# A change to a kernel

A Trainium2 kernel in raw Bass. Each change is traced through the code before it is run; then its result is given, and at the end why.

## The inputs

From the reference program:

~~~python
kernel_name = 'mk_recurrent_d1_jaxref_r8_f6554f'
_drawn_inputs = setup_inputs
def setup_inputs(seed: int=0):
    np.random.seed(seed)
    _w = jnp.asarray
    def _L0_attn_setup():
        import jax, jax.numpy as jnp
        import numpy as np
        B, L, D = (2, 256, 256)
        H, G, E = (16, 4, 128)
        KV = H // G
        OUT = D
        key = jax.random.key(seed)
        ks = jax.random.split(key, 12)
        s_in = 1.0 / np.sqrt(D)
        s_o = 1.0 / np.sqrt(H * E)
        return {'x': jax.random.normal(ks[0], (B, L, D), jnp.float32), 'Wq': jax.random.normal(ks[1], (D, H * E), jnp.float32) * s_in, 'bq': jnp.zeros((H * E,), jnp.float32), 'Wk': jax.random.normal(ks[2], (D, KV * E), jnp.float32) * s_in, 'bk': jnp.zeros((KV * E,), jnp.float32), 'Wv': jax.random.normal(ks[3], (D, KV * E), jnp.float32) * s_in, 'bv': jnp.zeros((KV * E,), jnp.float32), 'Wo': jax.random.normal(ks[4], (H * E, OUT), jnp.float32) * s_o, 'bo': jnp.zeros((OUT,), jnp.float32), 'gamma': jnp.ones((OUT,), jnp.float32), 'beta': jnp.zeros((OUT,), jnp.float32)}
    _L0_attn_in = _L0_attn_setup()
    def _L0_ffn_setup():
        import jax, jax.numpy as jnp
        import numpy as np
        HIDDEN = 256
        INTER = 1024
        BATCH, LOCAL_SEQ = (2, 512)
        key = jax.random.key(seed)
        k1, k2, k3 = jax.random.split(key, 3)
        h_shard = jax.random.normal(k1, (BATCH, LOCAL_SEQ, HIDDEN), dtype=jnp.float32)
        w_gate_up = jax.random.normal(k2, (2 * INTER, HIDDEN), dtype=jnp.float32) * 0.02
        w_down = jax.random.normal(k3, (HIDDEN, INTER), dtype=jnp.float32) * 0.02
        return {'h_shard': h_shard, 'w_gate_up': w_gate_up, 'w_down': w_down}
    _L0_ffn_in = _L0_ffn_setup()
    _d = {'L0_attn_x': _L0_attn_in['x'], 'L0_attn_Wq': _L0_attn_in['Wq'], 'L0_attn_bq': _L0_attn_in['bq'], 'L0_attn_Wk': _L0_attn_in['Wk'], 'L0_attn_bk': _L0_attn_in['bk'], 'L0_attn_Wv': _L0_attn_in['Wv'], 'L0_attn_bv': _L0_attn_in['bv'], 'L0_attn_Wo': _L0_attn_in['Wo'], 'L0_attn_bo': _L0_attn_in['bo'], 'L0_attn_gamma': _L0_attn_in['gamma'], 'L0_attn_beta': _L0_attn_in['beta'], 'L0_ffn_w_gate_up': _L0_ffn_in['w_gate_up'], 'L0_ffn_w_down': _L0_ffn_in['w_down']}
    _x0 = _d['L0_attn_x']
    _d['L0_attn_x'] = jax.random.normal(jax.random.fold_in(jax.random.key(seed), 1), (4, 512, 256), dtype=_x0.dtype)
    del _x0
    return _d
def setup_inputs(seed=0):
    import zlib
    import numpy as np
    out = dict(_drawn_inputs(seed))
    spreads = {'L0_attn_bq': (0.0, 0.8),
     'L0_attn_bk': (0.0, 0.8),
     'L0_attn_bv': (0.0, 0.8),
     'L0_attn_bo': (0.0, 0.8),
     'L0_attn_gamma': (1.0, 0.6),
     'L0_attn_beta': (0.0, 0.8)}
    factors = {'L0_attn_Wq': 8.0,
     'L0_attn_Wk': 8.0,
     'L0_attn_Wv': 8.0,
     'L0_attn_Wo': 8.0,
     'L0_ffn_w_gate_up': 2.798}
    for name, (base, spread) in spreads.items():
        noise = np.random.default_rng([zlib.crc32(name.encode()), seed]).standard_normal(out[name].shape)
        drawn = base * np.exp(spread * noise) if base else spread * noise
        out[name] = jnp.asarray(drawn.astype(out[name].dtype))
    for name, factor in factors.items():
        out[name] = (out[name] * factor).astype(out[name].dtype)
    return out
~~~

## The kernel

This version passes the check below. Parts that the changes do not touch are left out, as marked.

~~~python
import math
from contextlib import ExitStack
import numpy as np
import concourse.bass as bass
from concourse import mybir
F32 = mybir.dt.float32
F32R = mybir.dt.float32r
ALU = mybir.AluOpType
ACT = mybir.ActivationFunctionType
P = 128
B, L, D = 4, 512, 256
H, KV, E = 16, 4, 128
G = H // KV
F = 1024
DC = D // P
FC = F // P
T = L // P
EPS = 1e-5
SCALE = 1.0 / math.sqrt(E)
MASK = -1e9 / SCALE
# ... lines 21 to 27 stand in the diff
t2.0 V o t2.1 Q0 p2.0 W t2.2 Q1 p2.1 Q2 p2.2
t1.0 Q3 o S3.0 t1.1 p1.0 S3.1 p1.1 S3.2
t0.0 S3.3 o S2.0 S2.1 p0.0 S2.2 S2.3
# ... lines 31 to 36 stand in the diff
PAIRS = KV * PAIRS_OF_KV
SCORES_ALL = UNITS * G
def kv_of(u):
    return u // T
def tile_of(u):
    return T - 1 - u % T
def segment(kv, last=False, text=SEGMENT):
    unit = None
    for word in text.split():
        kind, rest = word[0], word[1:]
        if kind in "KVWQS" and last:
            continue
        of = kv + 1 if kind in "KVWQS" else kv
        kind = kind.lower()
        if kind == "q":
            yield kind, of, int(rest)
        elif kind in "kvw":
            yield kind, of
        elif kind == "o":
            if unit:
                yield kind, unit - 1
        else:
            t, i = map(int, rest.split("."))
            u = of * T + T - 1 - t
            if kind == "t":
                unit = u
            yield kind, u, i
    if last:
        yield "o", unit
def proj_index(step):
# ... lines 67 to 91 stand in the diff
        return stack.enter_context(nc.sbuf_tensor(name, shape, dt))
    def pb(name, shape, stack=ctx):
        return stack.enter_context(nc.psum_tensor(name, shape, F32))
    def sem(name):
        return ctx.enter_context(nc.semaphore(name))
    def pair(name, shape, stack=ctx):
        return [sb(f"{name}_{part}", shape, F32R, stack) for part in ("hi", "lo")]
    def f32(ap):
        return ap.bitcast(F32)
    x_v = x.rearrange("b (t p) d -> b p t d", p=P)
    out_v = out.rearrange("b (t p) d -> b p t d", p=P)
    g_v = g_scratch.rearrange("b (t p) d -> b p t d", p=P)
    wq_s = pair("wq", [P, DC, H * E])
    wk_s = pair("wk", [P, DC, KV * E])
    wv_s = pair("wv", [P, DC, KV * E])
    wo_s = pair("wo", [P, H, D])
    xnT = pair("xnT", [P, DC, B * L])
    norm = sb("norm", [P, B * T, 2])
    bias = sb("bias", [P, H + 2 * KV])
# ... lines 111 to 131 stand in the diff
    kT = pair("kT", [P, L])
    vT = sb("vT", [P, L])
    v_s = [pair(f"v{i}", [P, T, E]) for i in range(2)]
    probs = [sb(f"probs{t}", [P, G, (t + 1) * P]) for t in range(T)]
    pT = [pair(f"pT{i}", [P, G * P]) for i in range(2)]
    cT = pair("cT", [P, G * P])
    y = sb("y", [P, T, D])
    least = sb("least", [P, UNITS, G])
    total = sb("total", [P, UNITS, G])
    inv = sb("inv", [P, UNITS, G])
    x_b = sb("x_b", [P, T, D])
    g_b = sb("g_b", [P, T, D])
    xn_b = sb("xn_b", [P, T, D])
    res = sb("res", [P, T, D])
    stats3 = sb("stats3", [P, T, 6])
    mv3 = sb("mv3", [P, T, 2])
    ve3 = sb("ve3", [P, T])
    rstd3 = sb("rstd3", [P, T])
# ... lines 150 to 156 stand in the diff
    proj_ps = [down_ps[:, 0, :], down_ps[:, 1, :]]
# ... lines 158 to 166 stand in the diff
        sem("gate_done"), sem("up_done"), sem("gate_silu"), sem("hid_made"), sem("hid_hi"), sem("hid_split"))
    down_done, g_made, g_stored = sem("down_done"), sem("g_made"), sem("g_stored")
    g_free = sem("g_free")
    proj_done, proj_hi, proj_split = sem("proj_done"), sem("proj_hi"), sem("proj_split")
    scores_done, masked, exp_done, inv_made, probs_made = (
        sem("scores_done"), sem("masked"), sem("exp_done"), sem("inv_made"), sem("probs_made"))
    probsT_done, probsT_hi, probsT_split = sem("probsT_done"), sem("probsT_hi"), sem("probsT_split")
    ctx_done, ctx_hi, ctx_split = sem("ctx_done"), sem("ctx_hi"), sem("ctx_split")
    y_done, y_added = sem("y_done"), sem("y_added")
    x_b_in, g_b_in, xn_b_made, gelu_done, res_made = (
        sem("x_b_in"), sem("g_b_in"), sem("xn_b_made"), sem("gelu_done"), sem("res_made"))
# ... lines 178 to 184 stand in the diff
    wk_v = wk.rearrange("(c p) n -> p c n", p=P)
    wv_v = wv.rearrange("(c p) n -> p c n", p=P)
    wo_v = wo.rearrange("(h p) n -> p h n", p=P)
    half = F // 2
    pieces = []
    def gate_up_cols(w, lo, c):
        return w[:, c, :].rearrange("p (g n) -> p g n", g=2)[:, :, lo:lo + half]
    for lo in (0, half):
# ... lines 193 to 199 stand in the diff
        pieces.append([(wq_v[:, c:c + 1, :], (0, H * E, 1), [w[:, c:c + 1, :] for w in wq_s])])
    for i in range(2):
# ... lines 202 to 209 stand in the diff
    def parts():
        n = 0
        for k, piece in enumerate(pieces):
            for _, at, dst in piece:
# ... lines 214 to 221 stand in the diff
        def load_piece(k):
# ... lines 223 to 232 stand in the diff
        load_piece(1)
# ... lines 234 to 247 stand in the diff
            sp.dma_start(g_v[b], g_out[:]).then_inc(g_stored, 16)
            sp.wait_ge(g_stored, 16 * b + 16)
            sp.sem_inc(g_free, 1)
        sp.wait_ge(down_done, B)
# ... lines 252 to 272 stand in the diff
            pool.wait_ge(gelu_done, b + 1)
            pool.wait_ge(xn_b_made, b + 1)
# ... lines 275 to 281 stand in the diff
            for i, (other, op) in enumerate(((over_tiles(gamma_row), ALU.mult), (over_tiles(beta_row), ALU.add),
                                             (g_b[:], ALU.mult))):
                nc.gpsimd.tensor_tensor(res[:], res[:], other, op).then_inc(pool_chain, 1)
                pool.wait_ge(pool_chain, b * 3 + 2 + i)
            nc.gpsimd.tensor_tensor(res[:], res[:], x_b[:], ALU.add).then_inc(out_made, 1)
        def steps(b, order, ends=()):
            done = 0
            for step in order:
                if step[0] == "s":
                    _, u, g = step
                    pool.wait_ge(inv_made, b * SCORES_ALL + u * G + g + 1)
                    p = probs[tile_of(u)][:, g, :]
                    nc.gpsimd.tensor_tensor(p, p, inv[:, u % UNITS, g:g + 1].to_broadcast([P, (tile_of(u) + 1) * P]),
                                            ALU.mult).then_inc(probs_made, 1)
                    done += 1
                for at, work in ends:
                    if step[0] == "s" and done == at:
                        work(b)
        steps(0, segment(-1, text=AHEAD))
        steps(0, segment(0))
        with pool.Fori(0, B - 1) as b:
            for kv in range(1, KV):
                steps(b, segment(kv))
# ... lines 305 to 342 stand in the diff
                    act.wait_ge(proj_done, b * PROJ_ALL + n + 1)
                    if step[0] == "k":
                        nc.scalar.activation(kT[0][:], proj_ps[n % 2], ACT.Identity,
                                             bias=bias[:, H + kv:H + kv + 1]).then_inc(proj_hi, 1)
                    elif step[0] == "q":
                        h = step[2] * KV + kv
                        nc.scalar.activation(qT[step[2]][0][:], proj_ps[n % 2], ACT.Identity,
                                             bias=bias[:, h:h + 1]).then_inc(proj_hi, 1)
                    else:
                        nc.scalar.activation(v_s[kv % 2][0][:].rearrange("p t e -> p (t e)"), proj_ps[n % 2],
                                             ACT.Copy).then_inc(proj_hi, 1)
                elif step[0] == "s":
                    _, u, g = step
                    p = probs[tile_of(u)][:, g, :]
                    act.wait_ge(masked, b * SCORES_ALL + u * G + g + 1)
                    nc.scalar.activation(p, p, ACT.Exp, bias=least[:, u % UNITS, g:g + 1], scale=-1.0,
                                         accum_out=total[:, u % UNITS, g:g + 1]).then_inc(exp_done, 1)
                elif step[0] == "t":
                    r = pair_index(*step[1:])
                    act.wait_ge(probsT_done, b * PAIRS + r + 1)
                    nc.scalar.activation(pT[r % 2][0][:], probsT_ps[r % 2], ACT.Copy).then_inc(probsT_hi, 1)
                elif step[0] == "p" and step[2] == tile_of(step[1]):
                    act.wait_ge(ctx_done, b * UNITS + step[1] + 1)
# ... lines 366 to 428 stand in the diff
                dve.wait_ge(probsT_hi, b * PAIRS + r + 1)
                hi, lo = pT[r % 2]
                nc.vector.tensor_tensor(lo[:], probsT_ps[r % 2], f32(hi[:]), ALU.subtract).then_inc(probsT_split, 1)
            elif step[0] in "kwq":
                n = proj_index(step)
                kv = step[1] % KV
                taken = n - (step[1] + (step[0] != "k")) + 1
                dve.wait_ge(proj_hi, b * (PROJ_ALL - KV) + taken)
                if step[0] == "w":
                    hi, lo = (w[:].rearrange("p t e -> p (t e)") for w in v_s[kv % 2])
                    nc.vector.tensor_tensor(lo, proj_ps[n % 2], f32(hi), ALU.subtract).then_inc(proj_split, 1)
                else:
                    h = H + kv if step[0] == "k" else step[2] * KV + kv
                    hi, lo = kT if step[0] == "k" else qT[step[2]]
                    nc.vector.scalar_tensor_tensor(lo[:], proj_ps[n % 2], bias[:, h:h + 1], f32(hi[:]),
                                                   ALU.add, ALU.subtract).then_inc(proj_split, 1)
            else:
                dve.wait_ge(ctx_hi, b * UNITS + step[1] + 1)
                hi, lo = cT
                nc.vector.tensor_tensor(lo[:], ctx_ps, f32(hi[:]), ALU.subtract).then_inc(ctx_split, 1)
        def xn_again(b):
            dve.wait_ge(x_b_in, 16 * b + 16)
            for t in range(T):
                at = norm[:, bass.ds(b * T + t, 1), :]
                last = nc.vector.tensor_scalar(xn_b[:, t, :], x_b[:, t, :], at[:, 0, 0:1], at[:, 0, 1:2],
                                               ALU.subtract, ALU.mult)
            last.then_inc(xn_b_made, 1)
        def statistics(b):
            dve.wait_ge(res_made, b + 1)
            for t in range(T):
                last = nc.vector.bn_stats(stats3[:, t, :], res[:, t, :])
            last.then_inc(stats3_done, 1)
            dve.wait_ge(stats3_done, b + 1)
            nc.vector.memset(ve3[:], EPS)
            for t in range(T):
                last = nc.vector.bn_aggr(mv3[:, t, :], stats3[:, t, :])
            last.then_inc(aggr3_done, 1)
            dve.wait_ge(aggr3_done, b + 1)
            nc.vector.tensor_tensor(ve3[:], mv3[:, :, 1], ve3[:], ALU.add).then_inc(var3_made, 1)
        def norm_again(b):
            dve.wait_ge(rstd3_made, b + 1)
            for t in range(T):
# ... lines 471 to 476 stand in the diff
                    _, u, g = step
                    t = tile_of(u)
                    n = u * G + g
                    dve.wait_ge(scores_done, b * SCORES_ALL + n + 1)
                    nc.vector.memset(total[:, u % UNITS, g:g + 1], 0.0)
                    nc.vector.tensor_tensor_reduce(
                        out=probs[t][:, g, :], in0=scores_ps[n % 2][:, 0:(t + 1) * P],
                        in1=mask[:, (T - 1 - t) * P:], scale=-SCALE, scalar=BIG, op0=ALU.add, op1=ALU.min,
                        accum_out=least[:, u % UNITS, g:g + 1]).then_inc(masked, 1)
                elif step[0] == "inv":
                    _, u, g = step
                    dve.wait_ge(exp_done, b * SCORES_ALL + u * G + g + 1)
                    nc.vector.reciprocal(inv[:, u % UNITS, g:g + 1], total[:, u % UNITS, g:g + 1]).then_inc(inv_made, 1)
                elif step[0] == "low":
                    low_part(step[1], b)
                elif step[0] == "v":
# ... lines 493 to 495 left out
                    nc.vector.tensor_scalar(vT[:], proj_ps[n % 2], bias[:, h:h + 1], None,
                                            ALU.add).then_inc(proj_split, 1)
                else:
                    u = step[1]
                    t = tile_of(u)
                    dve.wait_ge(y_done, b * UNITS + u + 1)
                    base = bo_row if kv_of(u) % KV == 0 else y[:, t, :]
                    nc.vector.tensor_tensor(y[:, t, :], y_ps, base, ALU.add).then_inc(y_added, 1)
                for at, work in ends:
                    if step == at:
                        work(b)
        def low_of(kv, *step):
            return "low", (step[0], kv, *step[1:])
        steps(0, segment(-1, text=AHEAD))
        steps(0, segment(0))
        with dve.Fori(0, B - 1) as b:
# ... lines 512 to 521 stand in the diff
            for i, (a, c) in enumerate(PASSES):
# ... lines 523 to 564 stand in the diff
            if n >= 2:
                pe.wait_ge(proj_split, b * PROJ_ALL + n - 1)
            if kind == "w":
                pe.wait_ge(proj_split, b * PROJ_ALL + proj_index(("v", kv)) + 1)
                for j in range(T):
                    last = nc.tensor.transpose(proj_ps[n % 2][:, j * P:(j + 1) * P], vT[:, j * P:(j + 1) * P], ident[:])
            else:
                w_s = {"k": wk_s, "v": wv_s, "q": wq_s}[kind]
                at = (step[2] * KV + kv % KV if kind == "q" else kv % KV) * E
                row = b + kv // KV
                for c in range(DC):
                    last = product(proj_ps[n % 2], [w[:, c, at:at + E] for w in w_s],
                                   [w[:, c, bass.ds(row * L, L)] for w in xnT], c == 0, c == DC - 1)
            last.then_inc(proj_done, 1)
# ... lines 579 to 587 left out
        def transposes(b, u, j):
# ... lines 589 to 593 left out
            for g in range(G):
                last = nc.tensor.transpose(probsT_ps[r % 2][:, g * P:(g + 1) * P],
                                           probs[tile_of(u)][:, g, j * P:(j + 1) * P], ident[:])
            last.then_inc(probsT_done, 1)
        def values(b, u, j):
            r = pair_index(u, j)
            pe.wait_ge(probsT_split, b * PAIRS + r + 1)
            if j == 0:
                pe.wait_ge(proj_split, b * PROJ_ALL + proj_index(("w", kv_of(u))) + 1)
                if u:
                    pe.wait_ge(ctx_split, b * UNITS + u)
            last = product(ctx_ps, [w[:, j, :] for w in v_s[kv_of(u) % 2]], [w[:] for w in pT[r % 2]],
                           j == 0, j == tile_of(u))
            if j == tile_of(u):
                last.then_inc(ctx_done, 1)
        def output(b, u):
            pe.wait_ge(ctx_split, b * UNITS + u + 1)
            if u:
                pe.wait_ge(y_added, b * UNITS + u)
            for g in range(G):
                last = product(y_ps, [w[:, g * P:(g + 1) * P] for w in cT], [w[:, g * KV + kv_of(u) % KV, :] for w in wo_s],
# ... lines 615 to 620 stand in the diff
                if step[0] in "kvwq":
                    project(b, step)
                elif step[0] == "s":
                    scores(b, *step[1:])
                elif step[0] == "t":
                    transposes(b, *step[1:])
                elif step[0] == "p":
                    values(b, *step[1:])
                else:
                    output(b, step[1])
# ... lines 631 to 636 left out
        for kv in range(1, KV):
# ... lines 638 to 670 left out
~~~

## The check

Each version is built for the chip and then run in the instruction-level simulator with its race detector on. The run must end, and the outputs must be finite and agree with the reference within bounds. A version can fail by a data race, a semaphore race, a deadlock, NaN or inf, wrong values, a read of memory that it has not written, or a refusal by the build. The simulator fills memory that was never written with NaN and refuses most reads of bytes that still belong to an earlier tile.

## Change 1, to the kernel above

~~~diff
--- before.py
+++ after.py
@@ -21,7 +21,8 @@
 BIG = 3.0e38
 PASSES = ((0, 1), (1, 0), (0, 0))
 PIECE = 2048
-INVERSE_LAG = 2
+EXP_LAG = (2, 2, 2, 2)
+INVERSE_LAG = (3, 3, 3, 3)
 RAW_SLOTS = 2
 SEGMENT = """
 t3.0 s1.0 o t3.1 s1.1 p3.0 s1.2 t3.2 s1.3 p3.1 s0.0 s0.1 t3.3 s0.2 p3.2 s0.3 K p3.3
@@ -31,6 +32,7 @@
 """
 AHEAD = "K V Q0 W Q1 Q2 Q3 S3.0 S3.1 S3.2 S3.3 S2.0 S2.1 S2.2 S2.3"
 UNITS = KV * T
+LAST = (KV - 1) * T
 PROJ_OF_KV = 3 + G
 PROJ_ALL = KV * PROJ_OF_KV
 PAIRS_OF_KV = T * (T + 1) // 2
@@ -67,25 +69,30 @@
     return step[1] * PROJ_OF_KV + ["k", "v", "q0", "w", "q1", "q2", "q3"].index(step[0] + "".join(map(str, step[2:])))
 def pair_index(u, j):
     return kv_of(u) * PAIRS_OF_KV + sum(tile + 1 for tile in range(tile_of(u) + 1, T)) + j
+def behind(steps, lag, i):
+    for j, x in enumerate(steps[:i]):
+        if x[0] == "s":
+            turn = min(j + lag[tile_of(x[1])], len(steps))
+            if turn == i:
+                yield x
+def scalar_steps(steps):
+    steps = list(steps)
+    for i in range(len(steps) + 1):
+        yield from behind(steps, EXP_LAG, i)
+        if i < len(steps) and steps[i][0] != "s":
+            yield steps[i]
 def vector_steps(steps):
     steps = list(steps)
-    order = []
-    for i, step in enumerate(steps):
-        before = [x for x in steps[max(0, i - INVERSE_LAG):i + 1] if x[0] == "s"]
+    for i in range(len(steps) + 1):
+        step = steps[i] if i < len(steps) else ("end",)
         if step[0] == "s":
-            order.append(("masked", *step[1:]))
-        takes_low = [x for x in steps[max(0, i - 1):i] if x[0] in "kwqt" or x[0] == "p" and x[2] == tile_of(x[1])]
-        order += [("low", x) for x in takes_low]
-        if i >= INVERSE_LAG and steps[i - INVERSE_LAG][0] == "s":
-            order.append(("inv", *steps[i - INVERSE_LAG][1:]))
-        if step[0] in "vo":
-            order.append(step)
-        assert step[0] != "t" or ("s", step[1], G - 1) not in before
-    tail = steps[-INVERSE_LAG:]
-    if tail[-1][0] in "kwqt" or tail[-1][0] == "p":
-        order.append(("low", tail[-1]))
-    order += [("inv", *x[1:]) for x in tail if x[0] == "s"]
-    return order
+            yield "masked", *step[1:]
+        before = steps[i - 1] if i else ("start",)
+        if before[0] in ("k", "w", "q", "t") or before[0] == "p" and before[2] == tile_of(before[1]):
+            yield "low", before
+        yield from (("inv", *x[1:]) for x in behind(steps, INVERSE_LAG, i))
+        if step[0] in ("v", "o"):
+            yield step
 def build(nc, x, wq, wk, wv, wo, wgu, wd, bqkv, rows, ident_in, mask_in, g_scratch, out):
     ctx = ExitStack()
     def sb(name, shape, dt=F32, stack=ctx):
@@ -111,21 +118,22 @@
     rowc = sb("rowc", [P, 3, D])
     ident = sb("ident", [P, P])
     mask = sb("mask", [P, L])
-    neghalf = sb("neghalf", [P, B * T])
+    neghalf = sb("neghalf", [P, T])
+    warm = sb("warm", [P, 1])
     bo_row, gamma_row, beta_row = (rowc[:, i, :] for i in range(3))
     early = ExitStack()
     wgu_s = pair("wgu", [P, DC, 2 * F], early)
     wd_s = pair("wd", [P, FC, D], early)
     raw = [sb(f"raw{i}", [P, PIECE], F32, early) for i in range(RAW_SLOTS)]
     first = ExitStack()
-    x_all = sb("x_all", [P, B, T, D], F32, first)
     xn = sb("xn", [P, 2, T, D], F32, first)
+    x_row = [sb(f"x_row{b}", [P, T, D], F32, first) for b in range(B)]
     stats1 = sb("stats1", [P, B * T, 6], F32, first)
     ve1 = sb("ve1", [P, B * T], F32, first)
     first.close()
+    hidT = [pair(f"hidT{i}", [P, L], early) for i in range(2)]
     gate = sb("gate", [P, 2, L], F32, early)
     hid = sb("hid", [P, 2, L], F32, early)
-    hidT = [pair(f"hidT{i}", [P, L], early) for i in range(2)]
     g_out = sb("g_out", [P, T, D], F32, early)
     early.close()
     qT = [pair(f"qT{g}", [P, L]) for g in range(G)]
@@ -150,7 +158,8 @@
     bank = [pb(f"bank{i}", [P, 4, P]) for i in range(4)]
     down_ps = pb("down_ps", [P, T, L])
     flat = [b[:].rearrange("p a n -> p (a n)") for b in bank]
-    xT_ps = [flat[0:2], flat[2:4]]
+    xT_ps = [flat[0:2], flat[2:4],
+             [down_ps[:, 0, :], down_ps[:, 1, :]], [down_ps[:, 2, :], down_ps[:, 3, :]]]
     gate_ps, up_ps = flat[0:2], flat[2:4]
     scores_ps = flat[0:2]
     probsT_ps = flat[2:4]
@@ -158,9 +167,11 @@
     ctx_ps = down_ps[:, 2, :]
     y_ps = down_ps[:, 3, 0:D]
     x_in = [sem(f"x_in{b}") for b in range(B)]
-    const_in = sem("const_in")
+    ident_loaded, const_in = sem("ident_loaded"), sem("const_in")
     raw_in = [sem(f"raw_in{i}") for i in range(RAW_SLOTS)]
-    ffn_hi, ffn_split, attn_hi, attn_split = sem("ffn_hi"), sem("ffn_split"), sem("attn_hi"), sem("attn_split")
+    attn_in = [sem(f"attn_in{i}") for i in range(RAW_SLOTS)]
+    ffn_hi, ffn_split_dve, ffn_split_pool = sem("ffn_hi"), sem("ffn_split_dve"), sem("ffn_split_pool")
+    attn_hi, attn_split = sem("attn_hi"), sem("attn_split")
     stats_done, aggr_done, var_made, rstd_made = sem("stats_done"), sem("aggr_done"), sem("var_made"), sem("rstd_made")
     xn_made, xT_done, xT_hi, xT_split = sem("xn_made"), sem("xT_done"), sem("xT_hi"), sem("xT_split")
     gate_done, up_done, gate_silu, hid_made, hid_hi, hid_split = (
@@ -178,7 +189,10 @@
     stats3_done, aggr3_done, var3_made, rstd3_made, z_made, out_made, out_stored, pool_chain = (
         sem("stats3_done"), sem("aggr3_done"), sem("var3_made"), sem("rstd3_made"), sem("z_made"),
         sem("out_made"), sem("out_stored"), sem("pool_chain"))
-    consts_set = sem("consts_set")
+    table_warm = sem("table_warm")
+    tile_gelu, tile_var, tile_root, tile_normed, tile_chain_pool, tile_chain_dve, tile_out_pool, tile_out_dve, tile_scaled = (
+        sem("tile_gelu"), sem("tile_var"), sem("tile_root"), sem("tile_normed"), sem("tile_chain_pool"),
+        sem("tile_chain_dve"), sem("tile_out_pool"), sem("tile_out_dve"), sem("tile_scaled"))
     wgu_v = wgu.rearrange("(c p) (g n) -> p c g n", p=P, g=2)
     wd_v = wd.rearrange("(c p) n -> p c n", p=P)
     wq_v = wq.rearrange("(c p) n -> p c n", p=P)
@@ -193,7 +207,8 @@
         pieces.append([(wgu_v[:, c, :, lo:lo + half], (c * 2 * half, 2 * half, 2),
                         [gate_up_cols(w, lo, c) for w in wgu_s]) for c in range(DC)])
         if lo == 0:
-            pieces.append([(wd_v, (0, FC * D, FC), [w[:, :, :] for w in wd_s])])
+            pieces.append([(wd_v[:, i:i + FC // 2, :], (i * D, FC // 2 * D, FC // 2),
+                            [w[:, i:i + FC // 2, :] for w in wd_s]) for i in (0, FC // 2)])
     pieces.append([(wk_v, (0, DC * KV * E, DC), [w[:, :, :] for w in wk_s]),
                    (wv_v, (DC * KV * E, DC * KV * E, DC), [w[:, :, :] for w in wv_s])])
     for c in range(DC):
@@ -202,8 +217,11 @@
         hs = slice(i * H // 2, (i + 1) * H // 2)
         pieces.append([(wo_v[:, hs, :], (0, H // 2 * D, H // 2), [w[:, hs, :] for w in wo_s])])
     FFN_PIECES = 3
+    DVE_PARTS = (0, 4, 5)
+    POOL_PARTS = (1, 2, 3)
     FFN_PARTS = sum(len(p) for p in pieces[:FFN_PIECES])
     ALL_PARTS = sum(len(p) for p in pieces)
+    POOL_TILE = 2
     def raw_view(k, at):
         start, width, n = at
         return raw[k % RAW_SLOTS][:, start:start + width].rearrange("p (a n) -> p a n", a=n)
@@ -214,8 +232,9 @@
                 yield n, k, at, dst
                 n += 1
     def landed(eng, k):
-        eng.wait_ge(raw_in[k % RAW_SLOTS], 16 * len(pieces[k]) + 16 * sum(
-            len(pieces[i]) for i in range(k % RAW_SLOTS, k, RAW_SLOTS)))
+        loaded, start = (raw_in, 0) if k < FFN_PIECES else (attn_in, FFN_PIECES)
+        eng.wait_ge(loaded[k % RAW_SLOTS], 16 * sum(
+            len(pieces[i]) for i in range(start, k + 1) if i % RAW_SLOTS == k % RAW_SLOTS))
     block = ctx.enter_context(nc.Block())
     @block.sync
     def _(sp):
@@ -223,10 +242,10 @@
             for src, at, _ in pieces[k]:
                 sp.dma_start(raw_view(k, at), src).then_inc(raw_in[k % RAW_SLOTS], 16)
         def load_tokens(b):
-            sp.dma_start(x_all[:, b], x_v[b]).then_inc(x_in[b], 16)
+            sp.dma_start(x_row[b][:], x_v[b]).then_inc(x_in[b], 16)
         load_tokens(0)
         load_tokens(1)
-        sp.dma_start(ident[:], ident_in).then_inc(const_in, 16)
+        sp.dma_start(ident[:], ident_in).then_inc(ident_loaded, 16)
         load_piece(0)
         load_tokens(2)
         load_tokens(3)
@@ -234,14 +253,9 @@
         sp.dma_start(mask[:], mask_in).then_inc(const_in, 16)
         sp.dma_start(bias[:], bqkv).then_inc(const_in, 16)
         sp.dma_start(rowc[:], rows).then_inc(const_in, 16)
-        done_parts = 0
-        for k in range(RAW_SLOTS, len(pieces)):
-            done_parts += len(pieces[k - RAW_SLOTS])
-            if k - RAW_SLOTS < FFN_PIECES:
-                sp.wait_ge(ffn_split, done_parts)
-            else:
-                sp.wait_ge(attn_split, done_parts - FFN_PARTS)
-            load_piece(k)
+        sp.wait_ge(ffn_split_dve, 1)
+        sp.wait_ge(ffn_split_pool, 1)
+        load_piece(2)
         sp.sem_inc(g_free, 1)
         for b in range(B):
             sp.wait_ge(g_made, b + 1)
@@ -252,21 +266,56 @@
         for b in range(B):
             sp.dma_start(x_b[:], x_v[b]).then_inc(x_b_in, 16)
             sp.dma_start(g_b[:], g_v[b]).then_inc(g_b_in, 16)
-            sp.wait_ge(out_made, b + 1)
-            sp.dma_start(out_v[b], res[:]).then_inc(out_stored, 16)
-            sp.wait_ge(out_stored, 16 * b + 16)
+            if b < B - 1:
+                sp.wait_ge(out_made, b + 1)
+                sp.dma_start(out_v[b], res[:]).then_inc(out_stored, 16)
+                sp.wait_ge(out_stored, 16 * b + 16)
+        for i, t in enumerate(reversed(range(T))):
+            if t == POOL_TILE:
+                sp.wait_ge(tile_out_pool, 1)
+            else:
+                sp.wait_ge(tile_out_dve, i + 1 - (t < POOL_TILE))
+            sp.dma_start(out_v[B - 1][:, t, :], res[:, t, :]).then_inc(out_stored, 16)
+        sp.wait_ge(out_stored, 16 * (B - 1 + T))
     @block.gpsimd
     def _(pool):
         nc.gpsimd.memset(neghalf[:], -0.5).then_inc(pool_chain, 1)
         pool.wait_ge(pool_chain, 1)
-        pool.wait_ge(var_made, 1)
-        nc.gpsimd.tensor_tensor(norm[:, :, 1], ve1[:], neghalf[:], ALU.pow).then_inc(rstd_made, 1)
+        def root1(b):
+            pool.wait_ge(var_made, b + 1)
+            nc.gpsimd.tensor_tensor(norm[:, b * T:(b + 1) * T, 1], ve1[:, b * T:(b + 1) * T], neghalf[:],
+                                    ALU.pow).then_inc(rstd_made, 1)
+        def ffn_low(part):
+            for n, k, at, (hi, lo) in parts():
+                if n == part:
+                    pool.wait_ge(ffn_hi, n + 1)
+                    nc.gpsimd.tensor_tensor(lo, raw_view(k, at), f32(hi), ALU.subtract).then_inc(ffn_split_pool, 1)
+        root1(0)
+        root1(1)
+        ffn_low(POOL_PARTS[0])
+        root1(2)
+        root1(3)
+        for part in POOL_PARTS[1:]:
+            ffn_low(part)
+        def load_piece(k):
+            for src, at, _ in pieces[k]:
+                pool.dma_start(raw_view(k, at), src).then_inc(attn_in[k % RAW_SLOTS], 16)
+        pool.wait_ge(ffn_split_pool, len(POOL_PARTS))
+        load_piece(FFN_PIECES)
+        pool.wait_ge(ffn_split_dve, len(DVE_PARTS))
+        load_piece(FFN_PIECES + 1)
+        done_parts = FFN_PARTS
         for n, k, at, (hi, lo) in parts():
             if k >= FFN_PIECES:
                 landed(pool, k)
                 nc.gpsimd.tensor_copy(hi, raw_view(k, at)).then_inc(attn_hi, 1)
                 pool.wait_ge(attn_hi, n - FFN_PARTS + 1)
                 nc.gpsimd.tensor_tensor(lo, raw_view(k, at), f32(hi), ALU.subtract).then_inc(attn_split, 1)
+                if n + 1 == done_parts + len(pieces[k]):
+                    done_parts = n + 1
+                    if k + RAW_SLOTS < len(pieces):
+                        pool.wait_ge(attn_split, done_parts - FFN_PARTS)
+                        load_piece(k + RAW_SLOTS)
         def over_tiles(row):
             return row.rearrange("p (a n) -> p a n", a=1).to_broadcast([P, T, D])
         def residual(b):
@@ -275,7 +324,7 @@
             nc.gpsimd.tensor_tensor(res[:], res[:], xn_b[:], ALU.add).then_inc(res_made, 1)
         def root(b):
             pool.wait_ge(var3_made, b + 1)
-            nc.gpsimd.tensor_tensor(rstd3[:], ve3[:], neghalf[:, 0:T], ALU.pow).then_inc(rstd3_made, 1)
+            nc.gpsimd.tensor_tensor(rstd3[:], ve3[:], neghalf[:], ALU.pow).then_inc(rstd3_made, 1)
         def output(b):
             pool.wait_ge(z_made, b + 1)
             pool.wait_ge(g_b_in, 16 * b + 16)
@@ -305,38 +354,72 @@
             steps(b, segment(KV), ((G, residual), (2 * G, root), (2 * G, output)))
         for kv in range(1, KV):
             steps(B - 1, segment(kv, last=kv == KV - 1))
-        for work in (residual, root, output):
-            work(B - 1)
+        for i, t in enumerate(reversed(range(T))):
+            if t == 0:
+                at = (slice(None), POOL_TILE)
+                pool.wait_ge(tile_normed, 1)
+                pool.wait_ge(g_b_in, 16 * B)
+                for n, (other, op) in enumerate(((gamma_row, ALU.mult), (beta_row, ALU.add), (g_b[at], ALU.mult))):
+                    nc.gpsimd.tensor_tensor(res[at], res[at], other, op).then_inc(tile_chain_pool, 1)
+                    pool.wait_ge(tile_chain_pool, n + 1)
+                nc.gpsimd.tensor_tensor(res[at], res[at], x_b[at], ALU.add).then_inc(tile_out_pool, 1)
+            pool.wait_ge(tile_var, i + 1)
+            nc.gpsimd.tensor_tensor(rstd3[:, t:t + 1], ve3[:, t:t + 1], neghalf[:, 0:1], ALU.pow).then_inc(tile_root, 1)
     @block.scalar
     def _(act):
-        def weight_hi(piece):
+        def ffn_high(*which):
             for n, k, at, (hi, lo) in parts():
-                if k == piece:
+                if n in which:
                     landed(act, k)
                     nc.scalar.activation(hi, raw_view(k, at), ACT.Copy).then_inc(ffn_hi, 1)
-        for b in range(B):
+        def xT_high(b):
             for c in range(DC):
                 act.wait_ge(xT_done, b * DC + c + 1)
-                nc.scalar.activation(xnT[0][:, c, b * L:(b + 1) * L], xT_ps[b % 2][c], ACT.Copy).then_inc(xT_hi, 1)
-            if b == 1:
-                weight_hi(0)
-        weight_hi(1)
-        weight_hi(2)
-        with act.Fori(0, B) as b:
-            for c in range(FC):
-                act.wait_ge(gate_done, b * FC + c + 1)
-                nc.scalar.activation(gate[:, c % 2], gate_ps[c % 2], ACT.Silu).then_inc(gate_silu, 1)
-                act.wait_ge(hid_made, b * FC + c + 1)
-                nc.scalar.activation(hidT[c % 2][0][:], hid[:, c % 2], ACT.Copy).then_inc(hid_hi, 1)
+                nc.scalar.activation(xnT[0][:, c, b * L:(b + 1) * L], xT_ps[b][c], ACT.Copy).then_inc(xT_hi, 1)
+        def gate_part(b, c):
+            act.wait_ge(gate_done, b * FC + c + 1)
+            nc.scalar.activation(gate[:, c % 2], gate_ps[c % 2], ACT.Silu).then_inc(gate_silu, 1)
+        def hid_high(b, c):
+            act.wait_ge(hid_made, b * FC + c + 1)
+            nc.scalar.activation(hidT[c % 2][0][:], hid[:, c % 2], ACT.Copy).then_inc(hid_hi, 1)
+        def silu_out(b):
             act.wait_ge(g_free, b + 1)
             act.wait_ge(down_done, b + 1)
             nc.scalar.activation(g_out[:], down_ps[:, :, 0:D], ACT.Silu).then_inc(g_made, 1)
+        act.wait_ge(table_warm, 1)
+        nc.scalar.activation(warm[:], warm[:], ACT.Silu).then_inc(table_warm, 1)
+        ffn_high(0, 1)
+        xT_high(0)
+        xT_high(1)
+        gate_part(0, 0)
+        ffn_high(2, 3)
+        xT_high(2)
+        xT_high(3)
+        hid_high(0, 0)
+        for c in range(1, FC):
+            gate_part(0, c)
+            hid_high(0, c)
+            if c == 1:
+                ffn_high(4, 5)
+        with act.Fori(1, B) as b:
+            gate_part(b, 0)
+            silu_out(b - 1)
+            for c in range(FC):
+                if c:
+                    gate_part(b, c)
+                hid_high(b, c)
+        silu_out(B - 1)
         def gelu(b):
             act.wait_ge(x_b_in, 16 * b + 16)
             act.wait_ge(y_added, b * UNITS + UNITS)
             nc.scalar.activation(res[:], y[:], ACT.Gelu).then_inc(gelu_done, 1)
-        def steps(b, order, gelu_behind=None):
-            for step in order:
+        def tile_gelu_of(u):
+            act.wait_ge(x_b_in, 16 * B)
+            act.wait_ge(y_added, (B - 1) * UNITS + u + 1)
+            t = tile_of(u)
+            nc.scalar.activation(res[:, t, :], y[:, t, :], ACT.Gelu).then_inc(tile_gelu, 1)
+        def steps(b, order, gelu_behind=None, tiles_behind=None):
+            for step in scalar_steps(order):
                 if step[0] in "kwq":
                     n = proj_index(step)
                     kv = step[1] % KV
@@ -366,63 +449,84 @@
                     nc.scalar.activation(cT[0][:], ctx_ps, ACT.Copy).then_inc(ctx_hi, 1)
                 if step == gelu_behind:
                     gelu(b)
+                if tiles_behind and step in tiles_behind:
+                    tile_gelu_of(tiles_behind[step])
         steps(0, segment(-1, text=AHEAD))
         steps(0, segment(0))
         with act.Fori(0, B - 1) as b:
             for kv in range(1, KV):
                 steps(b, segment(kv))
             steps(b, segment(KV), gelu_behind=("t", KV * T, 1))
-        for kv in range(1, KV):
-            steps(B - 1, segment(kv, last=kv == KV - 1))
-        gelu(B - 1)
+        for kv in range(1, KV - 1):
+            steps(B - 1, segment(kv))
+        steps(B - 1, segment(KV - 1, last=True), tiles_behind={
+            ("t", LAST + 2, 0): LAST, ("p", LAST + 2, 1): LAST + 1, ("t", LAST + 3, 0): LAST + 2})
+        tile_gelu_of(LAST + 3)
     @block.vector
     def _(dve):
-        for b in range(B):
+        nc.vector.memset(warm[:], 0.0).then_inc(table_warm, 1)
+        def mean_and_variance(b):
             dve.wait_ge(x_in[b], 16)
             for t in range(T):
-                last = nc.vector.bn_stats(stats1[:, b * T + t, :], x_all[:, b, t, :])
-        last.then_inc(stats_done, 1)
-        dve.wait_ge(stats_done, 1)
-        for t in range(B * T):
-            last = nc.vector.bn_aggr(norm[:, t, :], stats1[:, t, :])
-        last.then_inc(aggr_done, 1)
-        dve.wait_ge(aggr_done, 1)
-        nc.vector.tensor_scalar(ve1[:], norm[:, :, 1], EPS, None, ALU.add).then_inc(var_made, 1)
-        dve.wait_ge(rstd_made, 1)
+                last = nc.vector.bn_stats(stats1[:, b * T + t, :], x_row[b][:, t, :])
+            last.then_inc(stats_done, 1)
+            dve.wait_ge(stats_done, b + 1)
+            for t in range(b * T, (b + 1) * T):
+                last = nc.vector.bn_aggr(norm[:, t, :], stats1[:, t, :])
+            last.then_inc(aggr_done, 1)
+            dve.wait_ge(aggr_done, b + 1)
+            nc.vector.tensor_scalar(ve1[:, b * T:(b + 1) * T], norm[:, b * T:(b + 1) * T, 1], EPS, None,
+                                    ALU.add).then_inc(var_made, 1)
         def normalise(b):
+            dve.wait_ge(rstd_made, b + 1)
+            if b >= 2:
+                dve.wait_ge(xT_done, (b - 1) * DC)
             for t in range(T):
-                last = nc.vector.tensor_scalar(xn[:, b % 2, t, :], x_all[:, b, t, :], norm[:, b * T + t, 0:1],
+                last = nc.vector.tensor_scalar(xn[:, b % 2, t, :], x_row[b][:, t, :], norm[:, b * T + t, 0:1],
                                                norm[:, b * T + t, 1:2], ALU.subtract, ALU.mult)
             last.then_inc(xn_made, 1)
         def xT_low(b):
             for c in range(DC):
                 dve.wait_ge(xT_hi, b * DC + c + 1)
                 part = [w[:, c, b * L:(b + 1) * L] for w in xnT]
-                nc.vector.tensor_tensor(part[1], xT_ps[b % 2][c], f32(part[0]), ALU.subtract).then_inc(xT_split, 1)
-        def weight_low(piece):
+                nc.vector.tensor_tensor(part[1], xT_ps[b][c], f32(part[0]), ALU.subtract).then_inc(xT_split, 1)
+        def ffn_low(*which):
             for n, k, at, (hi, lo) in parts():
-                if k == piece:
+                if n in which:
                     dve.wait_ge(ffn_hi, n + 1)
-                    nc.vector.tensor_tensor(lo, raw_view(k, at), f32(hi), ALU.subtract).then_inc(ffn_split, 1)
+                    nc.vector.tensor_tensor(lo, raw_view(k, at), f32(hi), ALU.subtract).then_inc(ffn_split_dve, 1)
+        def hid_part(b, c):
+            dve.wait_ge(up_done, b * FC + c + 1)
+            dve.wait_ge(gate_silu, b * FC + c + 1)
+            nc.vector.tensor_tensor(hid[:, c % 2], gate[:, c % 2], up_ps[c % 2], ALU.mult).then_inc(hid_made, 1)
+        def hid_low(b, c):
+            dve.wait_ge(hid_hi, b * FC + c + 1)
+            nc.vector.tensor_tensor(hidT[c % 2][1][:], hid[:, c % 2], f32(hidT[c % 2][0][:]),
+                                    ALU.subtract).then_inc(hid_split, 1)
+        mean_and_variance(0)
+        mean_and_variance(1)
         normalise(0)
         normalise(1)
         xT_low(0)
+        ffn_low(DVE_PARTS[0])
+        xT_low(1)
+        mean_and_variance(2)
+        mean_and_variance(3)
         normalise(2)
-        xT_low(1)
         normalise(3)
-        weight_low(0)
+        hid_part(0, 0)
         xT_low(2)
         xT_low(3)
-        weight_low(1)
-        weight_low(2)
-        with dve.Fori(0, B) as b:
+        hid_low(0, 0)
+        for c in range(1, FC):
+            hid_part(0, c)
+            hid_low(0, c)
+            if c == 1:
+                ffn_low(*DVE_PARTS[1:])
+        with dve.Fori(1, B) as b:
             for c in range(FC):
-                dve.wait_ge(up_done, b * FC + c + 1)
-                dve.wait_ge(gate_silu, b * FC + c + 1)
-                nc.vector.tensor_tensor(hid[:, c % 2], gate[:, c % 2], up_ps[c % 2], ALU.mult).then_inc(hid_made, 1)
-                dve.wait_ge(hid_hi, b * FC + c + 1)
-                nc.vector.tensor_tensor(hidT[c % 2][1][:], hid[:, c % 2], f32(hidT[c % 2][0][:]),
-                                        ALU.subtract).then_inc(hid_split, 1)
+                hid_part(b, c)
+                hid_low(b, c)
         def low_part(step, b):
             if step[0] == "t":
                 r = pair_index(*step[1:])
@@ -471,6 +575,33 @@
                 last = nc.vector.tensor_scalar(res[:, t, :], res[:, t, :], mv3[:, t, 0:1], rstd3[:, t:t + 1],
                                                ALU.subtract, ALU.mult)
             last.then_inc(z_made, 1)
+        def tile_statistics(u):
+            i, t = u - LAST, tile_of(u)
+            dve.wait_ge(tile_gelu, i + 1)
+            nc.vector.tensor_tensor(res[:, t, :], res[:, t, :], xn_b[:, t, :], ALU.add).then_inc(tile_chain_dve, 1)
+            dve.wait_ge(tile_chain_dve, i * 3 + 1)
+            nc.vector.bn_stats(stats3[:, t, :], res[:, t, :]).then_inc(tile_chain_dve, 1)
+            dve.wait_ge(tile_chain_dve, i * 3 + 2)
+            nc.vector.bn_aggr(mv3[:, t, :], stats3[:, t, :]).then_inc(tile_chain_dve, 1)
+            dve.wait_ge(tile_chain_dve, i * 3 + 3)
+            nc.vector.tensor_scalar(ve3[:, t:t + 1], mv3[:, t, 1:2], EPS, None, ALU.add).then_inc(tile_var, 1)
+        def tile_output(u):
+            i, t = u - LAST, tile_of(u)
+            r = res[:, t, :]
+            dve.wait_ge(tile_root, i + 1)
+            if t == POOL_TILE:
+                nc.vector.tensor_scalar(r, r, mv3[:, t, 0:1], rstd3[:, t:t + 1],
+                                        ALU.subtract, ALU.mult).then_inc(tile_normed, 1)
+                return
+            done = 3 * (i - (t < POOL_TILE))
+            dve.wait_ge(g_b_in, 16 * B)
+            nc.vector.scalar_tensor_tensor(r, r, mv3[:, t, 0:1], gamma_row, ALU.subtract, ALU.mult).then_inc(tile_scaled, 1)
+            dve.wait_ge(tile_scaled, done + 1)
+            nc.vector.scalar_tensor_tensor(r, r, rstd3[:, t:t + 1], beta_row, ALU.mult, ALU.add).then_inc(tile_scaled, 1)
+            dve.wait_ge(tile_scaled, done + 2)
+            nc.vector.tensor_tensor(r, r, g_b[:, t, :], ALU.mult).then_inc(tile_scaled, 1)
+            dve.wait_ge(tile_scaled, done + 3)
+            nc.vector.tensor_tensor(r, r, x_b[:, t, :], ALU.add).then_inc(tile_out_dve, 1)
         def steps(b, order, ends=()):
             for step in vector_steps(order):
                 if step[0] == "masked":
@@ -512,10 +643,19 @@
             for kv in range(1, KV):
                 steps(b, segment(kv), ((low_of(kv + 1, "k"), xn_again),) if kv == KV - 1 else ())
             steps(b, segment(KV), ((low_of(KV + 1, "q", 0), statistics), (low_of(KV + 1, "q", 2), norm_again)))
-        for kv in range(1, KV):
-            steps(B - 1, segment(kv, last=kv == KV - 1), ((("masked", (KV - 1) * T + T - 1, 0), xn_again),) if kv == KV - 1 else ())
-        statistics(B - 1)
-        norm_again(B - 1)
+        for kv in range(1, KV - 1):
+            steps(B - 1, segment(kv))
+        again = (("masked", LAST + T - 1, 0), xn_again)
+        steps(B - 1, segment(KV - 1, last=True), (
+            again,
+            (("o", LAST + 1), lambda b: tile_statistics(LAST)),
+            (("low", ("p", LAST + 2, 1)), lambda b: tile_statistics(LAST + 1)),
+            (("low", ("p", LAST + 2, 1)), lambda b: tile_output(LAST)),
+            (("o", LAST + 2), lambda b: tile_output(LAST + 1)),
+            (("o", LAST + 2), lambda b: tile_statistics(LAST + 2)),
+            (("low", ("p", LAST + 3, 0)), lambda b: tile_output(LAST + 2))))
+        tile_statistics(LAST + 3)
+        tile_output(LAST + 3)
     @block.tensor
     def _(pe):
         def product(dst, left, right, first, last):
@@ -523,42 +663,56 @@
                 ins = nc.tensor.matmul(dst, left[a], right[c], start=first and i == 0,
                                        stop=last and i == len(PASSES) - 1)
             return ins
-        pe.wait_ge(const_in, 64)
-        for b in range(B):
+        def transpose_tokens(b):
             pe.wait_ge(xn_made, b + 1)
-            if b >= 2:
-                pe.wait_ge(xT_split, (b - 1) * DC)
             for c in range(DC):
                 for t in range(T):
-                    last = nc.tensor.transpose(xT_ps[b % 2][c][:, t * P:(t + 1) * P],
+                    last = nc.tensor.transpose(xT_ps[b][c][:, t * P:(t + 1) * P],
                                                xn[:, b % 2, t, c * P:(c + 1) * P], ident[:])
                 last.then_inc(xT_done, 1)
-        def gate_up(b, c):
+        def gate_up(b, c, first=False):
             if c >= 2:
                 pe.wait_ge(hid_made, b * FC + c - 1)
-            if c in (0, FC // 2):
-                pe.wait_ge(ffn_split, len(pieces[0]) if c == 0 else FFN_PARTS)
+            if first and c in (0, FC // 2):
+                pe.wait_ge(ffn_split_dve, 1 if c == 0 else len(DVE_PARTS))
+                pe.wait_ge(ffn_split_pool, 1)
             for i, (ps, done) in enumerate(((gate_ps, gate_done), (up_ps, up_done))):
                 at = i * F + c * P
                 for k in range(DC):
                     last = product(ps[c % 2], [w[:, k, at:at + P] for w in wgu_s],
                                    [w[:, k, bass.ds(b * L, L)] for w in xnT], k == 0, k == DC - 1)
                 last.then_inc(done, 1)
-        def down(b, c):
-            if c == 0:
-                pe.wait_ge(ffn_split, len(pieces[0]) + len(pieces[1]))
+        def down(b, c, first=False):
+            if first and c in (0, FC // 2):
+                pe.wait_ge(ffn_split_pool, 2 if c == 0 else len(POOL_PARTS))
             pe.wait_ge(hid_split, b * FC + c + 1)
             for t in range(T):
                 last = product(down_ps[:, t, 0:D], [w[:, t * P:(t + 1) * P] for w in hidT[c % 2]],
                                [w[:, c, :] for w in wd_s], c == 0, c == FC - 1)
             return last
-        pe.wait_ge(xT_split, B * DC)
-        with pe.Fori(0, B) as b:
-            for c in range(FC):
-                gate_up(b, c)
-                if c:
-                    down(b, c - 1)
+        def ffn_row(b, first=False, last=False):
+            for c in range(1, FC):
+                gate_up(b, c, first)
+                if first and c == 1:
+                    transpose_tokens(2)
+                    transpose_tokens(3)
+                    pe.wait_ge(xT_split, B * DC)
+                down(b, c - 1, first)
+            if not last:
+                gate_next(b + 1)
             down(b, FC - 1).then_inc(down_done, 1)
+        def gate_next(b):
+            pe.wait_ge(hid_made, b * FC - 1)
+            gate_up(b, 0)
+        pe.wait_ge(ident_loaded, 16)
+        transpose_tokens(0)
+        transpose_tokens(1)
+        pe.wait_ge(xT_split, 2 * DC)
+        gate_up(0, 0, first=True)
+        ffn_row(0, first=True)
+        with pe.Fori(1, B - 1) as b:
+            ffn_row(b)
+        ffn_row(B - 1, last=True)
         def project(b, step):
             kind, kv = step[0], step[1]
             n = proj_index(step)
@@ -615,6 +769,7 @@
                                g == 0, g == G - 1)
             last.then_inc(y_done, 1)
         pe.wait_ge(attn_split, ALL_PARTS - FFN_PARTS)
+        pe.wait_ge(const_in, 48)
         pe.wait_ge(g_made, B)
         def steps(b, order):
             for step in order:
~~~

### Trace

1. The hunks in order.
 - Lags become per-tile tuples: `EXP_LAG` 2 (new), `INVERSE_LAG` 3. `LAST` = 12.
 - `behind`, `scalar_steps` and a new `vector_steps` order the ACT and DVE attention work.
 - SBUF: `neghalf` [P,T], `warm`, `x_all` split into `x_row[b]` after `xn`, `hidT` moved ahead of `gate`.
 - `xT_ps` gains four `down_ps` banks.
 - Semaphores: `ident_loaded`, `attn_in`, the two `ffn_split_*`, `table_warm`, `tile_*`.
 - `wd` is split into two parts, and `landed` is rewritten.
 - SP loads only pieces 0 to 2; Pool issues the others. Pool takes `root1`, three lo-parts and the last tiles.
 - ACT, DVE and PE interleave the first FFN row with the token work, and `gate_next` crosses rows.
 - The last row's output goes tile by tile. The PE's `const_in` wait becomes 48.

2. Aliasing. After 48 KiB of `wgu`/`wd` and 16 KiB of `raw`, `first` holds `xn` 64–72 KiB, `x_row0` 72–76, `x_row1` 76–80, `x_row2` 80–84, `x_row3` 84–88. After it closes, `hidT` lies on `xn`, `gate` on `x_row0`, `hid` on `x_row1`, `g_out` on `x_row2`. Does an early write hit live tokens? `gate_part(0, 0)` waits `gate_done` 1, which the PE gives after `xT_split` 4, so `normalise(0)` has finished. `hid_part(0, 0)` follows `normalise(1)` on DVE and waits on that same PE chain. `hid_high(0, 0)` writes bytes of `xn[:,0]`, still read by `transpose_tokens(2)`; ACT first passes `xT_high(3)`, whose last wait is `xT_done` 8. `hid_low(0, 0)` follows `xT_low(3)`. All ordered.

3. SBUF space. Persistent: 114688 for weights and `xnT`, plus 128+96+3072+512+2048+16+4 = 120564 bytes. Early peak: 65536+8192+16384+384+64 = 90560. The sum is 211124, under about 208 KiB; `neghalf` gave up 48 bytes and `warm` takes 4, or 32 if padded. It fits.

4. Weight parts. Piece 0 is parts 0,1; piece 1 is 2,3; piece 2 is 4,5. Part widths are 1024, so two fill `PIECE`. ACT raises `ffn_hi` in order 0 to 5. SP reloads `raw[0]` after `ffn_split_dve` 1 (part 0) and `ffn_split_pool` 1 (part 1): both readers are done. `landed` for piece 2 wants 64 = 32+32. The PE wants dve 1 and pool 1 at c=0, dve 3 at c=4, and for `down` pool 2 (wd chunks 0–3), then 3. The counts fit.

5. Pool loads. Piece 3 goes to `raw[1]` after pool 3; piece 4 to `raw[0]` after dve 3. In the loop n=7 ends piece 3: `attn_split` 2, then piece 5. Pieces 6 and 7 follow. `landed(5)` wants 48 on `attn_in[1]` (32+16); piece 7 wants 64. The Trainium skill warns that DMAs sharing a semaphore may fill each other's count; here every wait is for the total of all issued DMAs on that semaphore, so no partial count passes.

6. SP's `x_b` and `g_b` loads now follow `down_done` B and no longer any `attn_split` wait. Could they land on `raw` while Pool still reads it? Printed sizes put `x_b` at about 66.75–70.75 KiB and `g_b` up to 74.75, past `raw` (48–64), over `hidT` and `gate`, whose readers finished before `down_done`. `probs`, `pT`, `cT` and `y` do overlie `raw`, but are written only after the PE passes `attn_split`.

7. Startup deadlock? PE `gate_up(0,0)` needs part 1 from Pool, which sits after `root1(1)` and needs only `ffn_hi` 2. ACT's `ffn_high(2, 3)` follows `gate_part(0, 0)`, which then runs. Pool's `root1(2)` needs `mean_and_variance(2)`, placed after `xT_low(1)`. PE does `gate_up(0,1)` and then `transpose_tokens(2)`, whose `xn_made` 3 precedes DVE's `hid_part(0, 0)`. No cycle.

8. PSUM. `transpose_tokens(2)` and `(3)` use the `down_ps` banks, and `down` starts after `xT_split` 8. `gate_up(0,0)` reuses flat[0], flat[2] after `xT_split` 4; DVE's subtraction follows ACT's read, so both readers are out.

9. Row crossing. For row 1, `gate_next(1)` waits `hid_made` 7, so chunk 6 has left bank 0 of gate and up. `gate_up(1,1)` follows `down(0,7)`, which waited `hid_split` 8. Does `down(1,0)` overwrite `down_ps` before `silu_out(0)` reads it? It waits `hid_split` 9, from DVE after `hid_hi` 9, from ACT's `hid_high(1, 0)`, behind `silu_out(0)` on a queue the Trainium skill calls strict FIFO. `hidT[0]` for (1,0) is written after `gate_next(1)`, itself behind `down(0,6)` on the PE; the skill has matmuls complete in order. `silu_out(0)` needs `down_done` 1, which does not need it. The last trip, b=2, calls `gate_next(3)`; row 3 skips it.

10. Attention lags. Exp of a score at j runs on ACT before step j+2; its reciprocal comes on DVE at j+3. S2.2 and S2.3 flush at the list's end in order. Does a transpose wait on a reciprocal queued behind its own low part? s0.3 is followed by K, p3.3, t2.0, so its inv comes at t2.0, long before t0.0; S3 and S2 belong to the next segment's t steps. For S3.3 the inv comes at S2.1. `total` is cleared before the mask operation whose `masked` lets Exp write it.

11. Last row. "o" yields 11, 12, 13, 14, then 15, so every `ends` key exists: `("low", ("p", 14, 1))` has tile 1, and `("p", 15, 0)` tile 0. ACT's gelu of 12 waits `y_added` 48+13, given by o(12) earlier; DVE's statistics(12) after o(13) want `tile_gelu` 1, already reachable. Output(12) wants `tile_root` 1; output(13) wants 2 and sets `tile_normed`; Pool takes it only at t=0, after roots 1–3. `tile_scaled` bases are 0, 3, 6. SP waits dve 1, pool 1, dve 2, dve 3, and finally 16·7 = 112 = 48+64.

12. Is `xn_b` safe to read in `tile_statistics`, with `xn_b_made` not waited? The write is before later masked operations, whose `masked` reaches ACT and returns as `exp_done`, which DVE waits. `res` reuse is covered by `x_b_in` 64, issued after row 2's `out_stored`. Operands are SBUF on Pool; the two `scalar_tensor_tensor` steps give (r−mean)·gamma·rstd+beta, the same value but for rounding.

13. Constants: mask, bias and rowc make 48; `ident_loaded` 16 precedes the first transpose. `table_warm` 1 can come only from DVE, as ACT's own increment follows that wait.

14. No fault stands. The riskiest new access is `hid_high(0, 0)` over `xn`, closed by `act.wait_ge(xT_done, b * DC + c + 1)` in `xT_high(3)`. The forecast is a pass; the left-out waits in `scores` and `transposes` are unchanged.

Verdict before the run: it passes the check (chance of passing: 86 in 100).

### Result

The version passed the check.

## Why change 1 passed

A near version failed with a data race:

~~~text
RaceCondition: Single-core race (core 0)
WRITE(raw1) without proper synchronization with prior op READ(raw1) which is Pool instruction #12, but this WRITE is only synchronized with Pool instructions through #9. The current op is SDMA packets on SWDGE queue 0 (qPoolDynamic) engines 0,1,2,3,4,5,6,7,8,9,10,11,12,13,14,15 (#0 on engine 0).
Prior Instruction I-127 :  PL TensorTensor wait:S[ffn_hi]>=3 out=[dt.float32r@wd_lo_set:[[2048, 128], [1, 1024]]] in=[dt.float32@raw1_set:[[2048, 128], [1, 1024]], dt.float32@wd_hi_set:[[2048, 128], [1, 1024]]] op=AluOpType.subtract  update:S[ffn_split_pool]++1
[cut]
~~~

From that version to this one:

~~~diff
--- before.py
+++ after.py
@@ -170,4 +170,5 @@
     ident_loaded, const_in = sem("ident_loaded"), sem("const_in")
     raw_in = [sem(f"raw_in{i}") for i in range(RAW_SLOTS)]
+    attn_in = [sem(f"attn_in{i}") for i in range(RAW_SLOTS)]
     ffn_hi, ffn_split_dve, ffn_split_pool = sem("ffn_hi"), sem("ffn_split_dve"), sem("ffn_split_pool")
     attn_hi, attn_split = sem("attn_hi"), sem("attn_split")
@@ -232,6 +233,7 @@
                 n += 1
     def landed(eng, k):
-        eng.wait_ge(raw_in[k % RAW_SLOTS], 16 * len(pieces[k]) + 16 * sum(
-            len(pieces[i]) for i in range(k % RAW_SLOTS, k, RAW_SLOTS)))
+        loaded, start = (raw_in, 0) if k < FFN_PIECES else (attn_in, FFN_PIECES)
+        eng.wait_ge(loaded[k % RAW_SLOTS], 16 * sum(
+            len(pieces[i]) for i in range(start, k + 1) if i % RAW_SLOTS == k % RAW_SLOTS))
     block = ctx.enter_context(nc.Block())
     @block.sync
@@ -298,5 +300,6 @@
         def load_piece(k):
             for src, at, _ in pieces[k]:
-                pool.dma_start(raw_view(k, at), src).then_inc(raw_in[k % RAW_SLOTS], 16)
+                pool.dma_start(raw_view(k, at), src).then_inc(attn_in[k % RAW_SLOTS], 16)
+        pool.wait_ge(ffn_split_pool, len(POOL_PARTS))
         load_piece(FFN_PIECES)
         pool.wait_ge(ffn_split_dve, len(DVE_PARTS))
~~~

The likeliest break is Pool reloading `raw[1]`. Pool computes `POOL_PARTS = (1, 2, 3)`; parts 2 and 3 are `wd`, read from `raw[1]`. Pool then issues piece `FFN_PIECES` (3) into the same slot by DMA. What holds is `pool.wait_ge(ffn_split_pool, len(POOL_PARTS))`: three increments, one per finished subtraction, so both `raw1` reads are complete before the DMA starts. ACT's reads come earlier still, since each Pool subtraction waits for `ffn_hi`.

The near version lacked that line. Its message names a WRITE of `raw1` by SDMA packets on `qPoolDynamic` against a Pool READ with `wait:S[ffn_hi]>=3`, which is part 2 writing `wd_lo`. The write was known to follow Pool only through #9, not #12. The deciding rule comes from the message: standing earlier in Pool's program does not order a compute read before a later Pool DMA's write. The Trainium skill's PSUM page agrees that the sequencer waits only for earlier instructions to be dispatched.

The near version also shared `raw_in` between SP and Pool loads. The move to `attn_in` gives each semaphore one issuer, but the message does not test it; no run of that split alone is shown. For piece 4, `pool.wait_ge(ffn_split_dve, len(DVE_PARTS))` covers DVE's reads of `raw[0]`.

On a chip. No chip run of this version is shown, and a pass in the simulator leaves that open.

The trace in hindsight. The forecast was right. Step 5 decided it: "Piece 3 goes to `raw[1]` after pool 3" is the very wait the near version lacked, though the step did not say that Pool's own reads are what it guards, and step 14 ranked `hid_high(0, 0)` over `xn` as riskier. The recounts hold: `landed(5)` is 48, piece 7 is 64, the space total is 211124 bytes, the output waits end at 112. Step 14 leaned on left-out waits in `scores` and `transposes`; the pass settles that doubt for the simulator only.

To carry over. When an engine that computes on a buffer is also made to issue the DMA that refills it, look for a wait on the completion count of that engine's own last read before the DMA; program order on the engine is not enough.
